# Self- and cross-attention, then two layers of windowed attention and MLP

A Trainium2 kernel in raw Bass, and a series of changes to it. Each change is traced through the code, then its result is given.

One Python list of stages covers eight batches of self-attention, eight of cross-attention, and two layers of windowed attention followed by an MLP; each engine issues its part of a stage in list order. The tensor engine makes projections and scores in float32r with high and low parts, the scalar engine takes exponentials and writes most high parts, the vector and GpSimd engines compute low parts, maxima, sums and normalisation, and the sync engine starts DMAs. Semaphores and the engines' queues order everything: `bank_turns` numbers the uses of each PS bank, and `filled`, `drained` and `vacant` turn those numbers into waits. The buffers of the attention phase are released before those of the window phase are allocated, so bytes are reused, and a five-engine barrier ends each window and MLP phase.

## The inputs

The reference program's inputs, by name, type and shape:

~~~text
x: float32 [8, 512, 256]
ctx_1024: float32 [8, 512, 256]
L0_attn_w_qkv: float32 [256, 768]
L0_attn_w_proj: float32 [256, 256]
L0_xattn_Wq: float32 [256, 256]
L0_xattn_bq: float32 [256]
L0_xattn_Wk: float32 [256, 256]
L0_xattn_bk: float32 [256]
L0_xattn_Wv: float32 [256, 256]
L0_xattn_bv: float32 [256]
L0_xattn_Wo: float32 [256, 256]
L0_xattn_bo: float32 [256]
L0_ffn_wqkv: float32 [2, 256, 1536]
L0_ffn_q_scale: float32 [2, 64]
L0_ffn_k_scale: float32 [2, 64]
L0_ffn_wo: float32 [2, 512, 256]
L0_ffn_ln_g: float32 [2, 256]
L0_ffn_ln_b: float32 [2, 256]
L0_ffn_w1: float32 [2, 256, 1364]
L0_ffn_b1: float32 [2, 1364]
L0_ffn_w2: float32 [2, 682, 256]
L0_ffn_b2: float32 [2, 256]
~~~

## The kernel

This version passes the check below. Parts that the changes do not touch are left out, as marked.

~~~python
from contextlib import ExitStack
import numpy as np
import concourse.bass as bass
from concourse import mybir
F32 = mybir.dt.float32
F32R = mybir.dt.float32r
BF16 = mybir.dt.bfloat16
ALU = mybir.AluOpType
ACT = mybir.ActivationFunctionType
AX = mybir.AxisListType.X
P = 128
S = 512
D = 256
NB = 8
NV = 2 * NB
NU = 4 * NB
NEG = -3.0e38
def f(ap):
    return ap.bitcast(F32)
SELF_ORDER = (
    (1, "stats", (1,), 4), (1, "ot", (3,), 2), (1, "spread", (), 3), (2, "val", (0,), 0), (2, "val_out", (0,), 0), (2, "val_out", (1,), 0),
    (2, "ot_out", (2,), 2), (2, "val", (1,), 0), (2, "tr_hi", (0,), -1), (2, "tr", (0,), -1), (2, "tr", (1,), -1), (2, "tr_lo", (0,), -1),
# ... lines 23 to 36 left out
CROSS_ORDER = (
# ... lines 38 to 43 left out
    (11, "heads_lo", (0, 1), -1), (13, "ot_out", (3,), 2), (13, "negmax_out", (1,), 1), (13, "out_hi", (1,), 3), (13, "ot_out", (0,), 1),
    (14, "heads_hi", (0, 1), -1), (14, "bias1_out", (1, 0), -1), (14, "bias1", (1, 0), -1), (14, "heads_lo", (1, 0), -1), (15, "sums", (), 2),
    (15, "heads_out", (0, 1), -1), (15, "heads_hi", (1, 0), -1), (16, "bias1", (1, 1), -1), (16, "bias1_out", (1, 1), -1),
    (16, "heads_out", (1, 0), -1), (17, "ot", (1,), 1), (18, "maxtr", (0,), 0), (18, "negmax", (0,), 0), (18, "inv", (), 2),
    (19, "collect", (0,), 2), (19, "out_lo", (0,), 3), (19, "out_lo", (1,), 3), (20, "add_bo", (), 2), (20, "negmax_out", (0,), 0),
    (21, "heads_lo", (1, 1), -1), (21, "load_ctx", (), -2), (22, "heads_hi", (1, 1), -1), (22, "collect", (1,), 2), (23, "rstd", (0,), 3),
    (23, "norm", (0,), 3), (23, "scale", (0,), 2), (24, "stack", (0,), -1), (25, "rstd", (1,), 3), (25, "norm", (1,), 3),
    (25, "heads_out", (1, 1), -1), (26, "proj", (0,), 3), (26, "res", (0,), 3), (26, "ot", (2,), 1), (27, "inv_out", (), 2), (28, "res", (1,), 3),
    (28, "proj", (1,), 3), (31, "scale", (1,), 2), (31, "ot_out", (1,), 1),
)
LAST_STEP = (
    (0, "spread", (NV - 3,)), (0, "ot_out", (NV - 2, 2)), (0, "load_consts", ()), (0, "load_qkv", (0,)),
    (2, "ot", (NV - 2, 3)), (3, "ot_out", (NV - 2, 3)), (3, "sums", (NV - 2,)), (3, "collect", (NV - 2, 0)), (3, "collect", (NV - 2, 1)),
    (7, "inv", (NV - 2,)), (13, "inv_out", (NV - 2,)), (15, "spread", (NV - 2,)),
    (9, "out_hi", (NV - 3, 0)), (9, "out_lo", (NV - 3, 0)), (10, "out_hi", (NV - 3, 1)), (10, "out_lo", (NV - 3, 1)),
    (10, "window_consts", ()), (10, "rot", (0,)), (11, "add_bo", (NV - 2,)),
    (13, "proj", (NV - 3, 0)), (13, "res", (NV - 3, 0)), (13, "stats", (NV - 3, 0)), (13, "rstd", (NV - 3, 0)), (13, "norm", (NV - 3, 0)),
    (15, "proj", (NV - 3, 1)), (15, "res", (NV - 3, 1)), (15, "stats", (NV - 3, 1)), (15, "rstd", (NV - 3, 1)), (15, "norm", (NV - 3, 1)),
    (17, "scale", (NV - 2, 0)), (17, "scale", (NV - 2, 1)), (23, "out_hi", (NV - 2, 0)), (23, "out_lo", (NV - 2, 0)),
    (24, "out_hi", (NV - 2, 1)), (24, "out_lo", (NV - 2, 1)), (24, "add_bo", (NV - 1,)),
    (28, "proj", (NV - 2, 0)), (24, "res", (NV - 2, 0)), (24, "stats", (NV - 2, 0)), (24, "rstd", (NV - 2, 0)), (24, "norm", (NV - 2, 0)),
    (30, "proj", (NV - 2, 1)), (26, "res", (NV - 2, 1)), (26, "stats", (NV - 2, 1)), (26, "rstd", (NV - 2, 1)), (26, "norm", (NV - 2, 1)),
) + tuple((13 + k if k < 4 else 19 + k, "split_qkv", (0, k)) for k in range(10)) + (
    (31, "ot_out", (NV - 1, 2)), (31, "collect", (NV - 1, 0)),
)
LAST_BATCH = {
    (-3, 0): (("ot", NV - 1, 3), ("ot_out", NV - 1, 3), ("sums", NV - 1), ("collect", NV - 1, 1)),
    (-1, 0): (("inv", NV - 1), ("inv_out", NV - 1), ("spread", NV - 1)),
    (0, 0): (("scale", NV - 1, 0), ("out_hi", NV - 1, 0), ("scale", NV - 1, 1), ("out_lo", NV - 1, 0), ("out_hi", NV - 1, 1), ("out_lo", NV - 1, 1)),
    (0, 58): tuple((kind, NV - 1, half) for half in range(2) for kind in ("res", "stats")),
    (1, 0): tuple((kind, NV - 1, half) for half in range(2) for kind in ("proj", "rstd")),
    (1, 58): (("norm_last", 0), ("norm_last", 1), ("norm", NV - 1, 0), ("norm", NV - 1, 1), ("load_mlp", 0)),
}
def head_stages():
    out = []
    orders = [(range(0, NB), SELF_ORDER), (range(NB, NV), CROSS_ORDER)]
    lags = [k for _, order in orders for _, _, _, k in order]
    for step in range(min(lags), NV + 1):
        a, b = step, step - 1
        at = [[] for _ in range(32)]
        for batches, order in orders:
            for slot, kind, part, k in order:
                vb = step - k
                if vb in batches and (step < NV or k in (0, 1) or vb == NV - 4):
                    at[slot].append((kind, vb) + part)
                    if vb == NB - 1 and (kind, part) == ("rope", (1, 1)):
                        at[min(slot + 3, 31)] += [("load_w", 1, 0), ("load_w", 1, 1)]
                        at[min(slot + 11, 31)] += [("split_w", 1, 0), ("split_w", 1, 1)]
                    if vb == NB - 1 and (kind, part) == ("val", (1,)):
                        at[slot + 3].append(("load_w", 1, 2))
                        at[slot + 11].append(("split_w", 1, 2))
        if step == 2:
            at[10].append(("load_w", 1, 3))
            at[30].append(("split_w", 1, 3))
        if step == 3:
            at[20].append(("fold",))
        if step == NV:
            for slot, kind, part in LAST_STEP:
                at[slot].append((kind,) + part)
        for slot in range(32):
            g, k, half = slot // 8, slot // 2 % 4, slot % 2
            for i in range(2):
                both = [("score", b, g, k, half, i), ("amax", a, 4 * g + 2 * i + 1 - half, k)]
                out += [s for s in (both if half == 0 else both[::-1]) if 0 <= s[1] < NV]
            if half:
                n = 16 * b + 4 * g + k - 1
                if 0 <= n < 16 * NV:
                    out.append(("pv", n // 16, n // 4 % 4, n % 4))
            out += at[slot]
    return out + [("pv", NV - 1, 3, 3)]
WINDOW_ORDER = (
    ("wscore", 0, 0), ("wqk", 1, -1), ("wscore", 1, 0), ("wtr", None, -2), ("wtrl", None, -2), ("wsum", 1, -1), ("wrot", 1, -1), ("wres", None, 2),
    ("wmax", 1, 0), ("wval", None, -1), ("wout", None, 2), ("wtrh", None, -2), ("wpt", 2, 1), ("wqk", 0, -2), ("wsq", 1, -1), ("wexp", 0, 0),
    ("wrn", 0, -1), ("wqkt", 0, -1), ("wadd", 1, -1), ("wpt", 3, 1), ("wv", None, -1), ("wptc", 2, 1), ("wexp", 1, 0), ("wrecip", 0, 0),
    ("wqn", 0, -1), ("wmax", 2, 0), ("wqkl", 0, -1), ("wscore", 2, 0), ("wscale", 2, 1), ("wqkh", 0, -1), ("wscale", 3, 1), ("wscore", 3, 0),
    ("wrn", 1, -1), ("wmax", 3, 0), ("wqkl", 1, -1), ("wsum", 0, -2), ("wqkt", 1, -1), ("wptc", 3, 1), ("wsq", 0, -2), ("wqn", 1, -1), ("wpv", 0, 1),
    ("wqkh", 1, -1), ("wrot", 0, -2), ("wscale", 0, 0), ("wexp", 2, 0), ("chore_lo", None, 1), ("wrecip", 1, 0), ("wpv", 1, 1), ("wpt", 0, 0),
    ("wexp", 3, 0), ("wptc", 0, 0), ("wpt", 1, 0), ("chore", None, 0), ("woh", None, 1), ("wadd", 0, -2), ("wol", None, 1), ("wscale", 1, 0),
    ("wptc", 1, 0), ("wmax", 0, -1),
)
def window_stages(L, chores):
    out = [("wpad", L)]
    held = []
    first, last = min(k for _, _, k in WINDOW_ORDER), max(k for _, _, k in WINDOW_ORDER)
    for n in range(first, NU + last):
        if n == NU - 1:
            out += mlp_first(L)
        if n == NU + last - 1:
            out += [("mstat", L, 0), ("mnorm", L, 0)]
        for place, (kind, part, k) in enumerate(WINDOW_ORDER):
            u = n - k
            if L == 0:
                out += LAST_BATCH.get((n, place), ())
            if kind in ("wtr", "wtrh", "wtrl"):
                if n >= 0 and n % 4 < 2 and n // 4 + 1 < NB:
                    out.append((kind, L, n // 4 + 1, n % 4))
            elif kind == "chore":
                if chores:
                    held.append(chores.pop(0))
                    out += held[-1][0]
            elif kind == "chore_lo":
                if held:
                    out += held.pop(0)[1]
            elif 0 <= u < NU:
                out.append((kind, L, u) if part is None else (kind, L, u, part))
    for c in held:
        out += c[1]
    for c in chores:
        out += c[0] + c[1]
    return out + [("barrier",)]
def mlp_first(L):
    return [("mzero", L), ("mshift", L, 0), ("mshift", L, 1)]
def window_first(L):
    return [("wzero", L)] + [(kind, L, 0, half) for half in range(2) for kind in ("wtr", "wtrh", "wtrl")]
def mlp_stages(L, chores):
    out = [("mtr", L, 0, 0), ("mtr", L, 0, 1)]
    for b in range(NB + 1):
        if b == NB and L == 0:
            out += window_first(1)
        for c in range(6):
            if b < NB:
                out.append(("mup", L, b, c))
                if c == 3:
                    out.append(("mres", L, b))
            if b + 1 < NB and c == 0:
                out.append(("mstat", L, b + 1))
            if b + 1 < NB and c == 1:
                out.append(("mnorm", L, b + 1))
                if b + 2 < NB:
                    out.append(("mshift", L, b + 2))
            if b + 1 < NB and c in (2, 3):
                out.append(("mtr", L, b + 1, c - 2))
            if b >= 1 and c in (1, 2, 3, 4):
                out.append(("mdown", L, b - 1, c - 1))
            if chores and c % 2 and b >= 1:
                out += chores.pop(0)
    return out + [("barrier",)]
def all_stages():
    out = [("begin",)] + [("load_w", 0, j) for j in range(4)] + [("loads",)] + [("split_w", 0, j) for j in range(4)] + head_stages() + list(LAST_BATCH[-3, 0]) + window_first(0)
    out += window_stages(0, 6 * [([], [])] + [([("split_mlp", 0, k)], [("split_mlp_lo", 0, k)]) for k in range(14)])
    out += [("load_rot",), ("rot", 1), ("load_qkv", 1)]
    out += mlp_stages(0, [[("split_qkv", 1, k)] for k in range(10)])
    out += [("load_mlp", 1)]
    out += window_stages(1, [([("split_mlp", 1, k)], [("split_mlp_lo", 1, k)]) for k in range(14)])
    out += mlp_stages(1, [])
    return out
def bank_turns(stages):
    turns, n, fills = {}, [0] * 8, [0] * 8
    ring = [0, 0]
    def use(key, bank, counted=1):
        n[bank] += 1
        fills[bank] += counted
        turns[key] = (bank, n[bank], fills[bank])
    for s in stages:
        kind, a = s[0], s[1:]
        if s in (("proj", NV - 1, 0), ("proj", NV - 1, 1)):
            use(s, 3)
        elif kind in ("tr", "rope", "bias1", "val", "maxtr", "proj", "amax", "fold"):
            use(s, 4 + ring[0] % 4)
            ring[0] += 1
        elif kind == "score":
            use(s, ring[1] % 3)
            ring[1] += 1
        elif kind == "wtr":
            use(s, 2)
        elif kind == "wqk":
            use(s, a[2])
        elif kind == "wqkt":
            use(s, 2 - a[2])
        elif kind == "wval":
# ... lines 214 to 231 left out
def last_maxima(vb, half):
    last = {TURNS["amax", vb, h, q][0]: (h, q) for g in range(2 * half, 2 * half + 2) for q in range(4) for h in (4 * g + 1, 4 * g + 3, 4 * g, 4 * g + 2)}
    return last.values()
# ... lines 235 to 240 left out
STAGES = all_stages()
PLACES = places(STAGES)
TURNS = bank_turns(STAGES)
SEMS = (
# ... lines 245 to 256 left out
def build(nc, t):
    with ExitStack() as ctx:
        sem = {n: ctx.enter_context(nc.semaphore("s_" + n)) for n in SEMS}
        PS = ctx.enter_context(nc.psum_tensor("PS", [P, 8, 512], F32))
        X = ctx.enter_context(nc.sbuf_tensor("X", [P, NB, 4, D], F32))
        ident = ctx.enter_context(nc.sbuf_tensor("ident", [P, P], F32))
        mhalf = ctx.enter_context(nc.sbuf_tensor("mhalf", [P, 16], F32))
        def aliases(*tensors):
            with ExitStack() as c:
                return [c.enter_context(nc.sbuf_tensor(*a)) for a in tensors]
        WQ0, WOF0 = aliases(("WQ0", [P, 2, 2, 1536], F32), ("WOF0", [P, 4, 2, D], F32))
        WQ, WOF = aliases(("WQ", [P, 2, 2, 1536], F32R), ("WOF", [P, 4, 2, D], F32R))
        with ExitStack() as c1:
            sb = lambda n, s, d: c1.enter_context(nc.sbuf_tensor(n, s, d))
            TM = sb("TM", [P, 2, 4, S], F32)
            HL = sb("HL", [P, 3, 2, S], F32R)
            xT = sb("xT", [P, 2, 2, S], F32R)
            WO0, = aliases(("WO0", [P, 2, 2, 2, D], F32))
            WO = sb("WO", [P, 2, 2, 2, D], F32R)
            cst = sb("cst", [P, 2, S], F32)
            OT = sb("OT", [P, 2, S], F32)
            OC = sb("OC", [P, 2, S], F32)
            OCr = sb("OCr", [P, 2, 2, S], F32R)
            RT = sb("RT", [P, 64], F32)
            RR = sb("RR", [P, 64], F32)
            LNT = sb("LNT", [P, 2, 64], F32)
# ... lines 283 to 285 left out
            W = sb("W", [P, 2, 2, 3, D], F32R)
            bq = sb("bq", [P, 4], F32)
            MX = sb("MX", [P, 2, 2, 4, 8], F32)
            MB = sb("MB", [P, 2, 4, 2, 8], F32R)
            NM = sb("NM", [16, S], F32R)
            VP = sb("VP", [P, 2, 4, 16, 17], F32)
            PT = sb("PT", [P, 2, 4, S], F32)
            QS = sb("QS", [P, 2, 8, S], F32R)
            KS = sb("KS", [P, 2, 8, S], F32R)
        c2 = ctx
        sb = lambda n, s, d: c2.enter_context(nc.sbuf_tensor(n, s, d))
# ... lines 297 to 308 left out
        XS, HN, ST = aliases(("XS", [P, 2, 4, P], F32), ("HN", [P, 2, 4, D], F32), ("ST", [P, 2, 128], F32))
        XT = sb("XT", [P, 2, 2, 2, S + 2], F32R)
        with ExitStack() as c3:
            sb = lambda n, s, d: c3.enter_context(nc.sbuf_tensor(n, s, d))
            qT = sb("qT", [P, 2, 8, 2, P], F32R)
            kT = sb("kT", [P, 4, 2, S], F32R)
            V = sb("V", [P, 4, S], F32)
            SQ = sb("SQ", [P, 2, S], F32)
            RA = sb("RA", [P, 2, S], F32)
            RB = sb("RB", [P, 2, S], F32)
            RI = sb("RI", [P, 2, 8], F32)
            PB = sb("PB", [P, 2, 8, 256], F32)
            PTB = sb("PTB", [P, 4, 4, P], F32)
            NMf = sb("NMf", [P, 2, 8], F32)
            SUM = sb("SUM", [P, 2, 8], F32)
            RC = sb("RC", [P, 2, 8], F32)
            OTr = sb("OTr", [P, 2, 4, P], F32R)
        sb = lambda n, s, d: ctx.enter_context(nc.sbuf_tensor(n, s, d))
        HT = sb("HT", [P, 2, 2, 2, S], F32R)
        TT = sb("TT", [P, S], F32)
        G = sb("G", [P, 2, S], F32)
        U = sb("U", [P, 2, S], F32)
        UR = sb("UR", [P, 2, 6, 2, S], F32R)
        Y = sb("Y", [P, 4, D], F32)
        LNF = sb("LNF", [P, 2, 64], F32)
        def filled(*stage):
            bank, _, n = TURNS[stage]
            return sem[f"filled{bank}"], n
        def drained(*stage):
            bank, n, _ = TURNS[stage]
            return sem[f"drained{bank}"], n
        def vacant(e, *stage):
            bank, n, _ = TURNS[stage]
            if n > 1:
                e.wait_ge(sem[f"drained{bank}"], n - 1)
            return bank
        def fills(*stage):
            return sem[f"filled{TURNS[stage][0]}"]
        def drains(*stage):
            return sem[f"drained{TURNS[stage][0]}"]
        def nth(*stage):
            return PLACES[stage]
        def n_xhi(vb, i):
            return 2 * vb + i + 1 if vb < NB else 2 * NB + 4 * (vb - NB) + i + 1
        def n_split(vb, qk, tile):
            return 4 * vb + 2 * qk + tile + 1
        def n_weight(kind, j, kc):
            return 8 * kind + 2 * ((1, 2, 3, 0)[j] if kind else j) + kc + 1
        def stacked(vb):
            return 192 * (vb // 2 + 1)
        def heads_written(e, vb, qk, tile):
            i = n_split(vb, qk, tile) - 1
            e.wait_ge(sem[f"heads{i % 3}"], 16 * (i // 3 + 1))
        barriers = {}
        def barrier(e):
            k = barriers[e] = barriers.get(e, 0) + 1
            e.drain().then_inc(sem["barrier"], 1)
            e.wait_ge(sem["barrier"], 5 * k)
        def terms(out, L, R, pe, first, last):
            pe.matmul(out, L[0], R[0], start=first, stop=False)
            pe.matmul(out, L[0], R[1], start=False, stop=False)
            return pe.matmul(out, L[1], R[0], start=False, stop=last)
        def weight_source(kind, j, kc):
            if j < 3:
                return W0[:, kc, 1, j], W[:, kc, 0, j], W[:, kc, 1, j]
            return WO0[:, kind, kc, 1], WO[:, kind, kc, 0], WO[:, kind, kc, 1]
        def qkv_source(k):
            if k < 6:
                c, kc = divmod(k, 2)
                n = slice(512 * c, 512 * c + 512)
                return WQ[:, kc, 0, n], WQ[:, kc, 1, n], WQ0[:, kc, 1, n], lambda L: t["f_wqkv"][L, kc * P:(kc + 1) * P, n]
            kc = k - 6
            return WOF[:, kc, 0], WOF[:, kc, 1], WOF0[:, kc, 1], lambda L: t["f_wo"][L, kc * P:(kc + 1) * P, :]
# ... lines 382 to 388 left out
        def tensor(pe):
# ... lines 390 to 400 left out
            def project(vb, qk, tile, j, bank):
                cols_ = slice(tile * P, (tile + 1) * P)
                for kc in range(2):
                    m = terms(PS[:, bank, :], (W[:, kc, 0, j, cols_], W[:, kc, 1, j, cols_]), (xT[:, kc, 0], xT[:, kc, 1]), pe, kc == 0, kc == 1)
                return m
            def weights_ready(kind, j):
                pe.wait_ge(sem["w_lo"], n_weight(kind, j, 1))
            def rope(vb, qk, tile):
# ... lines 409 to 412 left out
                project(vb, qk, tile, qk, bank).then_inc(fills("rope", vb, qk, tile), 1)
            def bias1(vb, qk, tile):
                if qk:
                    pe.wait_ge(sem["ctx_lo"], 2 * (vb - NB) + 2)
                else:
                    pe.wait_ge(*drained("tr", vb, 0))
                    pe.wait_ge(*drained("tr", vb, 1))
                weights_ready(1, qk)
                bank = vacant(pe, "bias1", vb, qk, tile)
                project(vb, qk, tile, qk, bank).then_inc(fills("bias1", vb, qk, tile), 1)
            def val(vb, half):
                weights_ready(int(vb >= NB), 2)
                bank = vacant(pe, "val", vb, half)
                for i in range(2):
                    tok = slice((2 * half + i) * P, (2 * half + i + 1) * P)
                    for kc in range(2):
                        m = terms(PS[:, bank, i * D:(i + 1) * D], (xT[:, kc, 0, tok], xT[:, kc, 1, tok]),
                                  (W[:, kc, 0, 2], W[:, kc, 1, 2]), pe, kc == 0, kc == 1)
                m.then_inc(fills("val", vb, half), 1)
            def fold():
                pe.wait_ge(sem["bvo"], 16)
                weights_ready(1, 3)
                bank = vacant(pe, "fold")
                for kc in range(2):
                    for k in range(2):
                        m = pe.matmul(PS[:, bank, 0:D], bb[:, 0, kc * P:(kc + 1) * P], f(WO[:, 1, kc, k]), start=kc + k == 0, stop=kc + k == 2)
                m.then_inc(fills("fold"), 1)
            def amax(vb, h, qt):
                s, rows = vb % 2, slice(64 * (h % 2), 64 * (h % 2) + 48)
                pe.wait_ge(sem[f"stack{s}{h // 8}"], stacked(vb))
                bank = vacant(pe, "amax", vb, h, qt)
                pe.matmul(PS[:, bank, :], QS[rows, s, h // 2, qt * P:(qt + 1) * P], KS[rows, s, h // 2, :],
                          start=True, stop=True).then_inc(fills("amax", vb, h, qt), 1)
            def maxtr(vb, half):
                pe.wait_ge(sem["max_parts"], 2 * (2 * vb + half + 1))
                bank = vacant(pe, "maxtr", vb, half)
                for qt in range(4):
                    m = pe.transpose(PS[0:16, bank, qt * P:(qt + 1) * P], f(MB[:, half, qt]).rearrange("p a h -> p (a h)"), ident[:])
                m.then_inc(fills("maxtr", vb, half), 1)
            def score(vb, g, kt, half, i):
                s = vb % 2
# ... lines 454 to 458 left out
                pe.matmul(PS[:, bank, :], KS[rows, s, pair, kt * P:(kt + 1) * P], QS[rows, s, pair, :],
                          start=True, stop=True).then_inc(fills("score", vb, g, kt, half, i), 1)
            def pv(vb, g, kt):
                if g == 0 and kt == 0:
                    if vb == 0:
                        pe.wait_ge(sem["zero3"], 1)
                        pe.wait_ge(sem["ones_v"], 1)
                    pe.wait_ge(*drained("val", vb, 0))
                    pe.wait_ge(*drained("val", vb, 1))
                for half in range(2):
                    for i in range(2):
                        pe.wait_ge(*drained("score", vb, g, kt, half, i))
                if kt == 0 and (vb or g):
                    pe.wait_ge(sem["ot"], 4 * vb + g)
                for hh in range(4):
                    m = pe.matmul(PS[32 * hh:32 * hh + 17, 3, :], VP[:, vb % 2, kt, 4 * g + hh, :], PT[:, kt % 2, hh, :],
                                  start=kt == 0, stop=kt == 3)
                m.then_inc(sem["pv"], 1)
            def proj(vb, half):
                cross = int(vb >= NB)
                pe.wait_ge(sem["oc_lo"], 2 * vb + 2)
                weights_ready(cross, 3)
                bank = vacant(pe, "proj", vb, half)
                for i in range(2):
                    tok = slice((2 * half + i) * P, (2 * half + i + 1) * P)
                    for kc in range(2):
                        m = terms(PS[:, bank, i * D:(i + 1) * D], (OCr[:, kc, 0, tok], OCr[:, kc, 1, tok]),
                                  (WO[:, cross, kc, 0], WO[:, cross, kc, 1]), pe, kc == 0, kc == 1)
                m.then_inc(fills("proj", vb, half), 1)
            def wtr(L, b, half):
                if L:
# ... lines 490 to 510 left out
            def wqk(L, u, part):
                vacant(pe, "wqk", L, u, part)
                window_project(L, u, part, part).then_inc(fills("wqk", L, u, part), 1)
            def wval(L, u):
                vacant(pe, "wval", L, u)
                window_project(L, u, 2, 0).then_inc(fills("wval", L, u), 1)
# ... lines 517 to 541 left out
                pe.wait_ge(sem["p_scaled"], nth("wscale", L, u, hp))
                bank = vacant(pe, "wpt", L, u, hp)
                for h in range(2):
                    for j in js:
                        m = pe.transpose(PS[:, bank, (2 * h + j) * P:(2 * h + j + 1) * P],
                                         PB[:, u % 2, 2 * hp + h, j * P:(j + 1) * P], ident[:])
                m.then_inc(fills("wpt", L, u, hp), 1)
            def wpv(L, u, g):
                i = u % 4
                js = (0, 1) if i else (1,)
                pe.wait_ge(*drained("wval", L, u))
                if g == 0:
                    vacant(pe, "wo", L, u)
                for hp in (2 * g, 2 * g + 1):
                    pe.wait_ge(*drained("wpt", L, u, hp))
                    for j in js:
                        for h in range(2):
                            hh = 2 * hp + h
                            m = pe.matmul(PS[64 * h:64 * h + 64, 3, hp * P:(hp + 1) * P], V[:, i - 1 + j, hh * 64:hh * 64 + 64],
                                          PTB[:, hp, 2 * h + j], start=j == js[0], stop=j == 1)
                m.then_inc(sem["wpv"], 1)
            def wout(L, u):
                if u == 0:
                    pe.wait_ge(sem["qkv_lo"], 10 * L + 10)
                pe.wait_ge(*drained("wo", L, u))
# ... lines 567 to 576 left out
            def up_group(L, b, w, bank):
                for kc in range(2):
                    m = terms(PS[:, bank, :], [W1[:, kc, k, w * P:(w + 1) * P] for k in range(2)],
                              [HT[:, b % 2, kc, k] for k in range(2)], pe, kc == 0, kc == 1)
                return m
# ... lines 582 to 605 left out
        def scalar(act):
            def split_w(kind, j):
                for kc in range(2):
                    raw, hi, _ = weight_source(kind, j, kc)
                    act.wait_ge(sem[f"w_in{2 * j + kc}"], 16 * (kind + 1))
                    act.copy(hi, raw).then_inc(sem["w_hi"], 1)
            def tr_hi(vb, half):
                act.wait_ge(*filled("tr", vb, half))
                if vb and half == 0:
                    act.wait_ge(*filled("val", vb - 1, 1))
                act.copy(xT[:, half, 0], PS[:, TURNS["tr", vb, half][0], :]).then_inc(sem["x_hi"], 1)
            def ctx_hi(vb, kc):
                act.wait_ge(sem["ctx_in"], 16 * (vb - NB + 1))
                act.wait_ge(*filled("bias1", vb, 0, 1))
                act.copy(xT[:, kc, 0], tab[:, kc]).then_inc(sem["x_hi"], 1)
            def rope_out(vb, qk, tile):
                act.wait_ge(*filled("rope", vb, qk, tile))
                if vb:
                    act.wait_ge(sem["heads_lo"], n_split(vb - 1, qk, tile))
                act.activation(TM[:, qk, 2 * tile], PS[:, TURNS["rope", vb, qk, tile][0], :], ACT.Copy, scale=1.0 if qk else 0.25).then_inc(
                    drains("rope", vb, qk, tile), 1)
            def bias1_out(vb, qk, tile):
                if vb == NB:
                    act.wait_ge(sem["bq"], 16)
                act.wait_ge(*filled("bias1", vb, qk, tile))
                act.wait_ge(sem["heads_lo"], n_split(vb - 1, qk, tile))
                act.activation(TM[:, qk, tile], PS[:, TURNS["bias1", vb, qk, tile][0], :], ACT.Identity,
                               bias=bq[:, 2 * qk + tile:2 * qk + tile + 1]).then_inc(drains("bias1", vb, qk, tile), 1)
            def heads_hi(vb, qk, tile):
                n = n_split(vb, qk, tile)
                if vb < NB:
                    act.wait_ge(sem["rope_sum"], n)
                else:
                    act.wait_ge(*drained("bias1", vb, qk, tile))
                if n > 3:
                    act.wait_ge(sem[f"heads{(n - 1) % 3}"], 16 * ((n - 1) // 3))
                act.copy(HL[:, (n - 1) % 3, 0], TM[:, qk, tile]).then_inc(sem["heads_hi"], 1)
            def val_out(vb, half):
                if vb == 0:
                    act.wait_ge(sem["ones_v"], 1)
                if vb >= 2 and half == 0:
                    act.wait_ge(sem["pv"], 16 * (vb - 1))
                act.wait_ge(*filled("val", vb, half))
                src = PS[:, TURNS["val", vb, half][0], :].rearrange("p (t h d) -> p t h d", t=2, d=16)
                for i in range(2):
                    m = act.copy(VP[:, vb % 2, 2 * half + i, :, 0:16], src[:, i])
                m.then_inc(drains("val", vb, half), 1)
            def negmax(vb, half):
                act.wait_ge(*filled("maxtr", vb, half))
                if vb or half:
                    act.wait_ge(sem["negmax_in"], 32 * (2 * vb + half))
                else:
                    act.wait_ge(sem["ones_k"], 64)
                act.activation(NM[:], PS[0:16, TURNS["maxtr", vb, half][0], :], ACT.Copy, scale=-1.0).then_inc(drains("maxtr", vb, half), 1)
            def score(vb, g, kt, half, i):
                act.wait_ge(*filled("score", vb, g, kt, half, i))
                n = 16 * vb + 4 * g + kt
                if n >= 2 and half == 0 and i == 0:
                    act.wait_ge(sem["pv"], n - 1)
                act.activation(PT[:, kt % 2, 2 * i + half], PS[:, TURNS["score", vb, g, kt, half, i][0], :], ACT.Exp).then_inc(
                    drains("score", vb, g, kt, half, i), 1)
            def ot(vb, g):
                act.wait_ge(sem["pv"], 16 * vb + 4 * g + 4)
                if vb or g >= 2:
                    act.wait_ge(sem[f"ot_out{g % 2}"], 16 * (2 * vb + g // 2))
                act.copy(OT[:, g % 2], PS[:, 3, :]).then_inc(sem["ot"], 1)
            def out_hi(vb, tile):
                act.wait_ge(sem["oc_scaled"], 2 * vb + tile + 1)
                if vb and tile == 0:
                    act.wait_ge(*filled("proj", vb - 1, 1))
                act.copy(OCr[:, tile, 0], OC[:, tile]).then_inc(sem["oc_hi"], 1)
            def split_qkv(L, k):
                if L:
                    hi, _, raw, _ = qkv_source(k)
                    act.wait_ge(sem[f"qkv_in{k // 2}"], 32 * (L + 1))
                    act.copy(hi, raw).then_inc(sem["qkv_hi"], 1)
            def split_mlp(L, k):
                hi, _, raw, _ = mlp_source(k)
                act.wait_ge(sem[f"mlp_in{k}"], 16 * (L + 1))
                act.copy(hi, raw).then_inc(sem["mlp_hi"], 1)
            def wtrh(L, b, half):
                act.wait_ge(*filled("wtr", L, b, half))
# ... lines 688 to 692 left out
            def wsq(L, u, part):
                act.wait_ge(*filled("wqk", L, u, part))
                if u:
                    act.wait_ge(sem["sumsq"], nth("wsum", L, u - 1, part))
                act.activation(SQ[:, part], PS[:, part, :], ACT.Square).then_inc(sem["sq"], 1)
            def wv(L, u):
                act.wait_ge(*filled("wval", L, u))
                if u >= 3:
                    act.wait_ge(sem["wpv"], nth("wpv", L, u - 3, 1))
                act.copy(V[:, u % 4], PS[:, 0, :]).then_inc(drains("wval", L, u), 1)
# ... lines 703 to 740 left out
            def woh(L, u):
                act.wait_ge(sem["wpv"], nth("wpv", L, u, 1))
                if u:
                    act.wait_ge(*filled("wout", L, u - 1))
                act.copy(OTr[:, 0], PS[:, 3, :].rearrange("p (c t) -> p c t", t=P)).then_inc(sem["o_hi"], 1)
            def mtr(L, b, half):
                act.wait_ge(*drained("mtr", L, b, half))
                if b >= 2 and half == 0:
                    act.wait_ge(*filled("mup", L, b - 2, 5))
                act.copy(HT[:, b % 2, half, 0], TT[:]).then_inc(sem["ht_hi"], 1)
# ... lines 751 to 774 left out
        def vector(dve):
            def begin():
                dve.memset(f(NM[:]), 1.0).then_inc(sem["ones"], 1)
                dve.memset(PS[:, 3, :], 0.0).then_inc(sem["zero3"], 1)
            def split_w(kind, j):
                if kind == 0:
                    for kc in range(2):
                        raw, hi, lo = weight_source(kind, j, kc)
                        dve.wait_ge(sem["w_hi"], n_weight(kind, j, kc))
                        dve.tensor_tensor(lo, raw, f(hi), ALU.subtract).then_inc(sem["w_lo"], 1)
            def tr_lo(vb, half):
                bank = TURNS["tr", vb, half][0]
                dve.wait_ge(sem["x_hi"], n_xhi(vb, half))
                dve.tensor_tensor(xT[:, half, 1], PS[:, bank, :], f(xT[:, half, 0]), ALU.subtract).then_inc(drains("tr", vb, half), 1)
            def amax(vb, h, qt):
                dve.wait_ge(*filled("amax", vb, h, qt))
                c = 4 * (h % 2) + h % 8 // 2
                dve.tensor_reduce(MX[:, vb % 2, h // 8, qt, c:c + 1], PS[:, TURNS["amax", vb, h, qt][0], :], AX, ALU.max).then_inc(
                    drains("amax", vb, h, qt), 1)
            def fold():
                dve.wait_ge(*filled("fold"))
                dve.tensor_tensor(bb[:, 1], PS[:, TURNS["fold",][0], 0:D], bb[:, 1], ALU.add).then_inc(drains("fold"), 1)
            def inv(vb):
                dve.wait_ge(sem["sums_in"], 16 * (vb + 1))
                if vb:
                    dve.wait_ge(sem["recip_out"], 16 * vb)
                dve.reciprocal(RR[:], RT[:]).then_inc(sem["recip_rows"], 1)
            def res(vb, half):
                b = vb % NB
                xx = X[:, b, 2 * half:2 * half + 2]
                dve.wait_ge(*filled("proj", vb, half))
                if vb >= NB:
                    dve.wait_ge(sem["x_bo"], vb - NB + 1)
                dve.tensor_tensor(xx, PS[:, TURNS["proj", vb, half][0], :].rearrange("p (t d) -> p t d", t=2), xx, ALU.add).then_inc(
                    drains("proj", vb, half), 1)
            def stats(vb, half):
                n, T = 2 * vb + half, LNT[:, half]
                dve.wait_ge(*drained("proj", vb, half))
                for i in range(2):
                    dve.bn_stats(T[:, 6 * i:6 * i + 6], X[:, vb % NB, 2 * half + i]).then_inc(sem["stats"], 1)
                for i in range(2):
                    dve.wait_ge(sem["stats"], 2 * n + i + 1)
                    m = dve.bn_aggr(T[:, 32 + 2 * i:34 + 2 * i], T[:, 6 * i:6 * i + 6])
                m.then_inc(sem["mean_var"], 1)
            def norm_last(half):
                b, T = NB - 1, LNT[:, half]
                dve.wait_ge(sem["rstd"], 2 * NV - 1 + half)
                for i in range(2):
                    x = X[:, b, 2 * half + i]
                    m = dve.tensor_scalar(x, x, T[:, 32 + 2 * i:33 + 2 * i], T[:, 48 + i:49 + i], ALU.subtract, ALU.mult)
                m.then_inc(sem["normed_last"], 1)
            def window_consts():
                dve.wait_ge(sem["mask_in"], 16)
                for i in range(2):
                    dve.tensor_copy(mask[:, i], mk[:]).then_inc(sem["mask"], 1)
                dve.tensor_copy(identbf[:], ident[:]).then_inc(sem["mask"], 1)
            def rotations(L):
                dve.wait_ge(sem["rot_in"], 16 * (L + 1))
                if L == 0:
                    dve.wait_ge(sem["qks_in"], 16)
                for j in range(4):
                    dve.tensor_tensor(rot[:, j], rot[:, j], qks[:, L, j:j + 1, :].broadcast_to([P, 4, 64]), ALU.mult).then_inc(sem["rot"], 1)
            def split_qkv(L, k):
                if L == 0:
                    hi, lo, raw, _ = qkv_source(k)
                    dve.wait_ge(sem[f"qkv_in{k // 2}"], 32)
                    dve.tensor_copy(hi, raw).then_inc(sem["qkv_hi"], 1)
                    dve.wait_ge(sem["qkv_hi"], k + 1)
                    dve.tensor_tensor(lo, raw, f(hi), ALU.subtract).then_inc(sem["qkv_lo"], 1)
            def wzero(L):
                if L:
                    dve.wait_ge(*filled("mtr", 0, NB - 1, 1))
                else:
                    dve.wait_ge(sem["pv"], 16 * NV)
                dve.memset(f(XT[:, :, 1, :, 0:1]), 0.0).then_inc(sem["xt_zero"], 1)
            def wtrl(L, b, half):
                dve.wait_ge(sem["xt_hi"], nth("wtrh", L, b, half))
                hi, lo = (XT[:, b % 2, half, k, half:half + S] for k in range(2))
                dve.tensor_tensor(lo, PS[:, 2, :], f(hi), ALU.subtract).then_inc(drains("wtr", L, b, half), 1)
            def wrot(L, u, part):
                i = u % 4
                ps = PS[:, part, :].rearrange("p (h d) -> p h d", d=64)
                if u == 0:
                    dve.wait_ge(sem["rot"], 4 * L + 4)
                else:
                    dve.wait_ge(*filled("wqkt", L, u - 1, part))
# ... lines 861 to 868 left out
            def wsum(L, u, part):
                dve.wait_ge(sem["sq"], nth("wsq", L, u, part))
                if u:
                    dve.wait_ge(sem["qk_normed"], nth("wqn", L, u - 1, part))
                dve.tensor_reduce(RI[:, part], SQ[:, part].rearrange("p (h d) -> p h d", d=64), AX, ALU.add).then_inc(sem["sumsq"], 1)
            def wadd(L, u, part):
                dve.wait_ge(*drained("wqk", L, u, part))
                dve.tensor_tensor(RA[:, part], RA[:, part], RB[:, part], ALU.add).then_inc(sem["roped"], 1)
# ... lines 877 to 901 left out
            def wol(L, u):
                dve.wait_ge(sem["o_hi"], nth("woh", L, u))
                dve.tensor_tensor(OTr[:, 1], PS[:, 3, :].rearrange("p (c t) -> p c t", t=P), f(OTr[:, 0]), ALU.subtract).then_inc(
                    drains("wo", L, u), 1)
# ... lines 906 to 911 left out
            def mzero(L):
                dve.wait_ge(*filled("wval", L, NU - 1))
                dve.memset(XS[0:1, :, 0, :], 0.0).then_inc(sem["xs_zero"], 1)
            def mstat(L, b):
                s, n = b % 2, 8 * (NB * L + b)
                T = ST[:, s]
# ... lines 918 to 928 left out
            def mnorm(L, b):
                s = b % 2
                T = ST[:, s]
# ... lines 932 to 987 left out
        def gpsimd(pool):
            def begin():
                pool.memset(mhalf[:], -0.5).then_inc(sem["minus_half"], 1)
                pool.memset(VP[:], 1.0).then_inc(sem["ones_v"], 1)
# ... lines 992 to 997 left out
            def mix(vb, qk, tile):
                T = TM[:, qk]
# ... lines 1000 to 1005 left out
            def mix_sum(vb, qk, tile):
                T = TM[:, qk]
# ... lines 1008 to 1017 left out
            def ctx_lo(vb, kc):
                pool.wait_ge(sem["x_hi"], n_xhi(vb, 2 + kc))
                pool.tensor_tensor(xT[:, kc, 1], tab[:, kc], f(xT[:, kc, 0]), ALU.subtract).then_inc(sem["ctx_lo"], 1)
# ... lines 1021 to 1035 left out
            def out_lo(vb, tile):
                pool.wait_ge(sem["oc_hi"], 2 * vb + tile + 1)
                pool.tensor_tensor(OCr[:, tile, 1], OC[:, tile], f(OCr[:, tile, 0]), ALU.subtract).then_inc(sem["oc_lo"], 1)
# ... lines 1039 to 1068 left out
            def split_qkv(L, k):
                if L:
                    hi, lo, raw, _ = qkv_source(k)
                    pool.wait_ge(sem["qkv_hi"], 10 + k + 1)
                    pool.tensor_tensor(lo, raw, f(hi), ALU.subtract).then_inc(sem["qkv_lo"], 1)
            def split_mlp_lo(L, k):
                hi, lo, raw, _ = mlp_source(k)
                pool.wait_ge(sem["mlp_hi"], 14 * L + k + 1)
                pool.tensor_tensor(lo, raw, f(hi), ALU.subtract).then_inc(sem["mlp_lo"], 1)
# ... lines 1078 to 1088 left out
            def wpad(L):
                if L == 0:
                    pool.wait_ge(sem["pv"], 16 * NV)
                pool.memset(f(qT[:]), 0.0).then_inc(sem["q_pad"], 1)
# ... lines 1093 to 1098 left out
            def mstat(L, b):
                n = NB * L + b + 1
                T = ST[:, b % 2]
# ... lines 1102 to 1106 left out
            def mtr(L, b, half):
                n = 2 * (NB * L + b) + half + 1
                pool.wait_ge(sem["ht_hi"], n)
                pool.tensor_tensor(HT[:, b % 2, half, 1], TT[:], f(HT[:, b % 2, half, 0]), ALU.subtract).then_inc(sem["ht_lo"], 1)
            def mup(L, b, c):
                n = P if c < 5 else 64
                pool.wait_ge(sem["u_hi"], 6 * (NB * L + b) + c + 1)
                pool.tensor_tensor(UR[0:n, b % 2, c, 1], U[0:n, c % 2], f(UR[0:n, b % 2, c, 0]), ALU.subtract).then_inc(sem["u_lo"], 1)
# ... lines 1115 to 1148 left out
            def load_x(b):
                sp.dma_start(X[:, b], t["x"][b].rearrange("(t p) d -> p t d", p=P)).then_inc(sem[f"x_in{b}"], 16)
            def begin():
                sp.dma_start(ident[:], t["c_ident"]).then_inc(sem["ident"], 16)
                load_x(0)
# ... lines 1154 to 1261 left out
            def load_rot():
                sp.dma_start(rot[:], t["c_rot"]).then_inc(sem["rot_in"], 16)
# ... lines 1264 to 1313 left out
def layout(inputs, NB=8):
# ... lines 1315 to 1334 left out
    H = i["L0_ffn_w2"].shape[1]
# ... lines 1336 to 1349 left out
def kernel(**inputs):
# ... lines 1351 to 1354 left out
    t = {k: nc.dram_tensor(k, a.shape, mybir.dt.from_np(a.dtype), kind="ExternalInput").ap() for k, a in arrays.items()}
    t["out"] = nc.dram_tensor("out", (8, S, D), F32, kind="ExternalOutput").ap()
    t["x2s"] = nc.dram_tensor("x2s", (8, P, 4, D), F32, kind="Internal").ap()
    t["rs"] = nc.dram_tensor("rs", (P, 64), F32, kind="Internal").ap()
    t["od"] = nc.dram_tensor("od", (2, 4 * P, S), F32, kind="Internal").ap()
    t["hs"] = nc.dram_tensor("hs", (2, 2, 2 * P, 2, S), F32, kind="Internal").ap()
# ... lines 1361 to 1364 left out
~~~

## The check

Each version is built for the chip and then run in the instruction-level simulator with its race detector on. The run must end, and the outputs must be finite and agree with the reference within bounds. A version can fail by a data race (a PSUM bank conflict among them), a semaphore race, a deadlock, NaN or inf, wrong values, a read of memory that it has not written, or a refusal by the build. The simulator fills memory that was never written with NaN and refuses most reads of bytes that still belong to an earlier tile.

## Change 1, to the kernel above

~~~diff
--- before.py
+++ after.py
@@ -837,15 +837,11 @@
             def split_qkv(L, k):
                 if L == 0:
                     hi, lo, raw, _ = qkv_source(k)
-                    dve.wait_ge(sem[f"qkv_in{k // 2}"], 32)
-                    dve.tensor_copy(hi, raw).then_inc(sem["qkv_hi"], 1)
                     dve.wait_ge(sem["qkv_hi"], k + 1)
                     dve.tensor_tensor(lo, raw, f(hi), ALU.subtract).then_inc(sem["qkv_lo"], 1)
             def wzero(L):
                 if L:
                     dve.wait_ge(*filled("mtr", 0, NB - 1, 1))
-                else:
-                    dve.wait_ge(sem["pv"], 16 * NV)
                 dve.memset(f(XT[:, :, 1, :, 0:1]), 0.0).then_inc(sem["xt_zero"], 1)
             def wtrl(L, b, half):
                 dve.wait_ge(sem["xt_hi"], nth("wtrh", L, b, half))
~~~

In layer 0 the vector engine's split_qkv loses its qkv_in wait and its tensor_copy into hi, and wzero loses its wait on pv. Two things are to be checked: whether some instruction still writes hi and raises qkv_hi to k + 1 before the vector engine's subtract, and whether the attention-phase buffers that share XT's bytes are finished with when the layer 0 memset in wzero runs.

The vector engine's `split_qkv(0, k)` now starts with `dve.wait_ge(sem["qkv_hi"], k + 1)`. The scalar and GpSimd versions begin with `if L:` and do nothing for layer 0, so the deleted `dve.tensor_copy(hi, raw)` was the layer 0 write of hi. What still raises qkv_hi is the scalar engine's `act.copy(hi, raw)` with L = 1. Those ten stages stand in `mlp_stages(0, ...)`, past the `("barrier",)` that ends `window_stages(0, ...)`.

`split_qkv(0, 0)` stands at slot 13 of step NV, and the vector engine stops there with qkv_hi at 0 against 1. The first barrier waits for 5 increments, one from each engine, and the vector engine's lies behind the stopped wait. The scalar engine therefore never passes that barrier to the copy that would supply the 1. The circle is closed.

XT is allocated after `c1`, which holds PT and VP, has been released. The deleted wait for 16 * NV = 256 kept the memset behind the last pv, so its loss is a second risk, wherever XT shares bytes with buffers still in use. `window_first(0)` follows `head_stages()`, so that memset is never reached.

Verdict: it deadlocks.

Result: the version deadlocked.

~~~text
DeadlockException: Deadlock detected!
simulate(): machine quiescent with 11 timeline(s) still parked — deadlock:
  Core 0: ACT waits for PL, PL waits for DVE, DVE waits for ACT.
  Core 0: ACT is stuck at I-24470 (EventSemaphore, just before kernel.py:676): s_oc_scaled (Sem170) is 28 and must be >= 29. PL I-36380 (TensorTensor, kernel.py:1031) would add 1, but comes 6 instructions after I-36370, where PL is stuck; 3 more instructions would add to it.
  Core 0: PL is stuck at I-36370 (TensorScalarPtr, kernel.py:1041): s_mean_var (Sem174) is 27 and must be >= 28. DVE I-30920 (BNStatsAggregate, kernel.py:817) would add 1, but comes 7 instructions after I-30908, where DVE is stuck; 4 more instructions would add to it.
[cut]
~~~

## Change 2, to the kernel above

This one passes the check and is taken as given; a later change starts from it.

~~~diff
--- before.py
+++ after.py
@@ -53,16 +53,16 @@
 )
 LAST_STEP = (
     (0, "spread", (NV - 3,)), (0, "ot_out", (NV - 2, 2)), (0, "load_consts", ()), (0, "load_qkv", (0,)),
-    (2, "ot", (NV - 2, 3)), (3, "ot_out", (NV - 2, 3)), (3, "sums", (NV - 2,)), (3, "collect", (NV - 2, 0)), (3, "collect", (NV - 2, 1)),
-    (7, "inv", (NV - 2,)), (13, "inv_out", (NV - 2,)), (15, "spread", (NV - 2,)),
-    (9, "out_hi", (NV - 3, 0)), (9, "out_lo", (NV - 3, 0)), (10, "out_hi", (NV - 3, 1)), (10, "out_lo", (NV - 3, 1)),
+    (2, "ot", (NV - 2, 3)), (3, "ot_out", (NV - 2, 3)), (3, "collect", (NV - 2, 0)), (3, "sums", (NV - 2,)), (3, "collect", (NV - 2, 1)),
+    (4, "out_hi", (NV - 3, 0)), (5, "out_lo", (NV - 3, 0)), (5, "out_hi", (NV - 3, 1)), (6, "out_lo", (NV - 3, 1)),
+    (6, "inv", (NV - 2,)), (7, "inv_out", (NV - 2,)), (8, "spread", (NV - 2,)),
+    (9, "proj", (NV - 3, 0)), (9, "res", (NV - 3, 0)), (9, "stats", (NV - 3, 0)), (9, "rstd", (NV - 3, 0)), (9, "norm", (NV - 3, 0)),
     (10, "window_consts", ()), (10, "rot", (0,)), (11, "add_bo", (NV - 2,)),
-    (13, "proj", (NV - 3, 0)), (13, "res", (NV - 3, 0)), (13, "stats", (NV - 3, 0)), (13, "rstd", (NV - 3, 0)), (13, "norm", (NV - 3, 0)),
-    (15, "proj", (NV - 3, 1)), (15, "res", (NV - 3, 1)), (15, "stats", (NV - 3, 1)), (15, "rstd", (NV - 3, 1)), (15, "norm", (NV - 3, 1)),
-    (17, "scale", (NV - 2, 0)), (17, "scale", (NV - 2, 1)), (23, "out_hi", (NV - 2, 0)), (23, "out_lo", (NV - 2, 0)),
-    (24, "out_hi", (NV - 2, 1)), (24, "out_lo", (NV - 2, 1)), (24, "add_bo", (NV - 1,)),
-    (28, "proj", (NV - 2, 0)), (24, "res", (NV - 2, 0)), (24, "stats", (NV - 2, 0)), (24, "rstd", (NV - 2, 0)), (24, "norm", (NV - 2, 0)),
-    (30, "proj", (NV - 2, 1)), (26, "res", (NV - 2, 1)), (26, "stats", (NV - 2, 1)), (26, "rstd", (NV - 2, 1)), (26, "norm", (NV - 2, 1)),
+    (12, "proj", (NV - 3, 1)), (12, "res", (NV - 3, 1)), (12, "stats", (NV - 3, 1)), (12, "rstd", (NV - 3, 1)), (12, "norm", (NV - 3, 1)),
+    (13, "scale", (NV - 2, 0)), (13, "out_hi", (NV - 2, 0)), (13, "scale", (NV - 2, 1)), (14, "out_hi", (NV - 2, 1)),
+    (14, "out_lo", (NV - 2, 0)), (15, "out_lo", (NV - 2, 1)), (16, "add_bo", (NV - 1,)),
+    (18, "proj", (NV - 2, 0)), (18, "res", (NV - 2, 0)), (18, "stats", (NV - 2, 0)), (19, "rstd", (NV - 2, 0)), (20, "norm", (NV - 2, 0)),
+    (21, "proj", (NV - 2, 1)), (21, "res", (NV - 2, 1)), (21, "stats", (NV - 2, 1)), (22, "rstd", (NV - 2, 1)), (22, "norm", (NV - 2, 1)),
 ) + tuple((13 + k if k < 4 else 19 + k, "split_qkv", (0, k)) for k in range(10)) + (
     (31, "ot_out", (NV - 1, 2)), (31, "collect", (NV - 1, 0)),
 )
@@ -551,6 +551,8 @@
                 js = (0, 1) if i else (1,)
                 pe.wait_ge(*drained("wval", L, u))
                 if g == 0:
+                    if L == 0 and u == 0:
+                        pe.wait_ge(sem["ot"], 4 * NV)
                     vacant(pe, "wo", L, u)
                 for hp in (2 * g, 2 * g + 1):
                     pe.wait_ge(*drained("wpt", L, u, hp))
~~~

## Change 3, on top of change 2

~~~diff
--- before.py
+++ after.py
@@ -551,8 +551,6 @@
                 js = (0, 1) if i else (1,)
                 pe.wait_ge(*drained("wval", L, u))
                 if g == 0:
-                    if L == 0 and u == 0:
-                        pe.wait_ge(sem["ot"], 4 * NV)
                     vacant(pe, "wo", L, u)
                 for hp in (2 * g, 2 * g + 1):
                     pe.wait_ge(*drained("wpt", L, u, hp))
~~~

The change removes the tensor engine's wait for ot to reach 4 * NV before the first wpv of layer 0. Two things are to be checked: whether vacant for the first "wo" turn waits on a drain of PS bank 3 by the last batch's res, and whether that drain is itself ordered after the scalar engine's ot(NV-1, 3) has read the bank.

`bank_turns` gives `("proj", NV - 1, 0)` and `("proj", NV - 1, 1)` bank 3, and both stand at key (1, 0). The first wpv, u = 0 with lag 1, comes later in iteration n = 1. It writes `PS[..., 3, ...]`, and `wol` reads that bank before raising `drains("wo")`, so "wo" takes bank 3 turns after the two proj turns. `vacant` waits for n - 1 drains, which includes both raised by res(NV-1, 0) and res(NV-1, 1). The first wpv therefore cannot overwrite a proj result that res has not read.

Each of those res stages waits for its proj to fill the bank, and proj waits for oc_lo at 2 * 15 + 2 = 32. That count comes from out_lo(NV-1, 1), which waits for oc_hi 32 from the scalar engine's out_hi(NV-1, 1). On the scalar queue ot(NV-1, 3), under key (-3, 0), stands ahead of out_hi, under key (0, 0). The Trainium skill's PSUM page calls that queue strict FIFO, so the copy out of bank 3 ends first. The order is ot, out_hi, out_lo, proj, res, wpv, and the removed wait for 64 repeated it.

Verdict: it passes the check.

Result: the version passed the check.

## Change 4, on top of change 3

~~~diff
--- before.py
+++ after.py
@@ -130,10 +130,8 @@
             out += mlp_first(L)
         if n == NU + last - 1:
             out += [("mstat", L, 0), ("mnorm", L, 0)]
-        for place, (kind, part, k) in enumerate(WINDOW_ORDER):
+        for kind, part, k in WINDOW_ORDER:
             u = n - k
-            if L == 0:
-                out += LAST_BATCH.get((n, place), ())
             if kind in ("wtr", "wtrh", "wtrl"):
                 if n >= 0 and n % 4 < 2 and n // 4 + 1 < NB:
                     out.append((kind, L, n // 4 + 1, n % 4))
~~~

window_stages no longer inserts LAST_BATCH entries while it walks WINDOW_ORDER; all_stages still adds the (-3, 0) entry. Two things are to be checked: whether inv through norm of batch NV-1 are still emitted, so that X for batch NB-1 is complete when the windows read it, and whether load_mlp(0) is still emitted, so that split_mlp's waits on mlp_in can be met.

`list(LAST_BATCH[-3, 0])` still enters ot, ot_out, sums and collect of batch 15. The other five keys were read only by `LAST_BATCH.get((n, place), ())`, so inv through norm, both norm_last stages and `("load_mlp", 0)` leave the list. X for batch 7 then lacks its last residual and normalisation, which is a fault, but wtr(0, 7, 0) stands at n = 24, where n // 4 + 1 = 7.

Chores are popped once per iteration from n = -2. Six empty ones take n = -2 to 3, so split_mlp(0, 0) comes at n = 4, before that wtr. There the scalar engine waits for mlp_in0 at 16. The one load left is `("load_mlp", 1)`, placed after `window_stages(0, ...)` and `mlp_stages(0, ...)`, each of which ends in a barrier.

With mlp_in0 at 0 the scalar engine stops. woh(0, 3) is next on its queue, so o_hi stays at the three counts of u = 0 to 2 and the vector engine stops at wol(0, 3). The barrier needs five arrivals and gets neither of theirs; the load lies beyond it, so the circle is closed.

Verdict: it deadlocks.

Result: the version deadlocked.

~~~text
DeadlockException: Deadlock detected!
simulate(): machine quiescent with 9 timeline(s) still parked — deadlock:
  Core 0: DVE waits for ACT, ACT waits for SP, SP waits for DVE.
  Core 0: DVE is stuck at I-31214 (TensorTensor, kernel.py:902): s_o_hi (Sem231) is 3 and must be >= 4. ACT I-24730 (TensorCopy, kernel.py:743) would add 1, but comes 2 instructions after I-24727, where ACT is stuck; 60 more instructions would add to it.
  Core 0: ACT is stuck at I-24727 (TensorCopy, kernel.py:683): s_mlp_in0 (Sem201) is 0 and must be >= 16. SP I-39846 (DMACopy, kernel.py:1252) would add 16, but comes 37 instructions after I-39800, where SP is stuck.
[cut]
~~~
